# A change to a kernel

A Trainium2 kernel in raw Bass. Each change is traced through the code before it is run; then its result is given, and at the end why.

## The inputs

From the reference program:

~~~python
kernel_name = 'mk_perceiver_d2_seqx_r4_e5e5e0'
~~~

The reference program's inputs, by name, type and shape:

~~~text
x: float32 [32, 64, 256]
ctx_512: float32 [32, 256, 128]
L0_xattn_Wq: float32 [256, 256]
L0_xattn_Wkv: float32 [512, 128]
L0_xattn_Wo: float32 [256, 256]
L0_attn_w_attn: float32 [256, 768]
L0_attn_b_attn: float32 [768]
L0_attn_w_proj: float32 [256, 256]
L0_attn_b_proj: float32 [256]
L0_ffn_w_gate: float32 [1024, 256]
L0_ffn_w_up: float32 [1024, 256]
L0_ffn_w_down: float32 [256, 1024]
L1_xattn_Wq: float32 [256, 256]
L1_xattn_bq: float32 [256]
L1_xattn_Wk: float32 [128, 256]
L1_xattn_bk: float32 [256]
L1_xattn_Wv: float32 [128, 256]
L1_xattn_bv: float32 [256]
L1_attn_W: float32 [768, 256]
L1_attn_b: float32 [768]
L1_ffn_gate_w: float32 [32, 256]
L1_ffn_gate_bias: float32 [32]
L1_ffn_expert_gate: float32 [32, 128, 256]
L1_ffn_expert_up: float32 [32, 128, 256]
L1_ffn_expert_down: float32 [32, 256, 128]
L1_ffn_shared_gate: float32 [256, 256]
L1_ffn_shared_up: float32 [256, 256]
L1_ffn_shared_down: float32 [256, 256]
~~~

## The kernel

This version passes the check below. Parts that the changes do not touch are left out, as marked.

~~~python
import concourse.bass as bass
from concourse import mybir
from contextlib import ExitStack
F32 = mybir.dt.float32
F32R = mybir.dt.float32r
BF16 = mybir.dt.bfloat16
ALU = mybir.AluOpType
ACT = mybir.ActivationFunctionType
AX = mybir.AxisListType
P = 128
BATCH, SEQ, DIM = 32, 64, 256
CTX, CDIM = 256, 128
HEADS = 16
HD = DIM // HEADS
TOK = BATCH * SEQ
NPAIR = TOK // P
HALF = 2
# ... lines 18 to 22 left out
SCALE = float(HD) ** -0.5
NEG = -1e30
GIVEN = {}
def given(s):
    return GIVEN.get(s.name, 0)
# ... lines 28 to 37 left out
def pipeline(eng, body, once=None):
# ... lines 39 to 62 left out
def build(nc, io, out, stages=6):
    with ExitStack() as ctx:
        def sb(name, shape, dt=F32):
            return ctx.enter_context(nc.sbuf_tensor(name, list(shape), dt))
        credits = {"tensor": [], "vector": [], "scalar": [], "gpsimd": []}
        def sem(name, credit=0, by=None):
            s = ctx.enter_context(nc.semaphore(name))
            if credit:
                GIVEN[s.name] = credit
                credits[by].append(s)
            return s
        ps = ctx.enter_context(nc.psum_tensor("ps", [P, 8, 512], F32))
        X = sb("X", [P, NPAIR, DIM])
        ident = sb("ident", [P, P])
        headmask = sb("headmask", [P, 8])
        oddmask = sb("oddmask", [P, 2])
        causal = sb("causal", [P, SEQ])
# ... lines 80 to 87 left out
        hT = sb("hT", [P, 2, HALF, P])
# ... lines 89 to 97 left out
        s_half = sem("s_half")
# ... lines 99 to 118 left out
        const_loads = [
            (ident, io["c_ident"]), (wq1, cin(io["wq1"])), (headmask, io["c_headmask"]),
            (wkv1, io["wkv1"]), (oddmask, io["c_oddmask"]), (wo1, cin(io["wo1"])), (ones, io["c_ones"]),
        ]
        late_loads = [
            (causal, io["c_causal"]),
# ... lines 125 to 133 left out
        def ln_dve(eng, n, i, u, between=None):
# ... lines 135 to 146 left out
            eng.nop(nofuse=True)
            eng.bn_aggr(lnmv[:, u, :], lnstat[:, u, :]).then_inc(ln_mv, 1)
        def ln_dve2(eng, n, i, u, reader=None, _=0):
# ... lines 150 to 153 left out
            eng.tensor_scalar(h[:, u, :], X[:, i, :], lnmv[:, u, 0:1], lnrs[:, u, :],
                              ALU.subtract, ALU.mult).then_inc(ln_h, 1)
        def ln_pool(eng, n, i, u):
            b = NPAIR * n
            eng.wait_ge(ln_mv, b + i + 1)
            eng.tensor_tensor(lneps[:, u, :], lnmv[:, u, 1:2], epsc[:, :], ALU.add).then_inc(ln_eps, 1)
            eng.wait_ge(ln_eps, b + i + 1)
            eng.tensor_tensor(lnrs[:, u, :], lneps[:, u, :], mhalf[:, :], ALU.pow).then_inc(ln_rs, 1)
        def transpose2(eng, dst, src):
            for c in range(HALF):
                ins = eng.transpose(dst[:, c * P:(c + 1) * P], src[:, c * P:(c + 1) * P], ident[:, :])
            return ins
        def ln_pe(eng, n, i, u, bank):
            eng.wait_ge(ln_h, NPAIR * n + i + 1)
            transpose2(eng, ps[:, bank, :], h[:, u, :]).then_inc(ln_T, 1)
        def ln_act(eng, n, i, u, bank, readers=None):
            eng.wait_ge(ln_T, given(ln_T) + lnt[n] + i + 1)
# ... lines 171 to 177 stand in the diff
                xin = io["x"].rearrange("(n p) d -> p n d", p=P)
                sp.dma_start(X[:, 0:2, :], xin[:, 0:2, :]).then_inc(s_x0, 16)
                for dst, src in const_loads:
                    sp.dma_start(dst[:], src).then_inc(s_const, 16)
            @block.vector
            def _(eng):
# ... lines 184 to 189 stand in the diff
            credits[name].clear()
        env = dict(locals())
        number = [0]
        def local(*layers):
            with ExitStack() as stack:
# ... lines 195 to 197 left out
                for layer, *args in layers:
                    layer(nc, ctx, env, *args)
# ... lines 200 to 218 left out
def cross_heads(nc, ctx, env):
    g = env
    sb, sem, ps, X, io = g["sb"], g["sem"], g["ps"], g["X"], g["io"]
    ident, headmask, oddmask, hT = g["ident"], g["headmask"], g["oddmask"], g["hT"]
# ... lines 223 to 225 left out
    wq, wkv, wo = g["wq1"], g["wkv1"], g["wo1"]
# ... lines 227 to 230 left out
    Qs = sb("Qs", [P, 2, HALF, P])
    Qh = sb("Qh", [P, 2, HALF, P], F32R); Ql = sb("Ql", [P, HALF, P])
    Qbh = sb("Qbh", [P, 2, HALF, 2, 8 * SEQ], F32R)
    Qbl = sb("Qbl", [P, 2, HALF, 2, 8 * SEQ], F32R)
    KTh = sb("KTh", [P, 2, HALF, 2 * CTX], F32R); KTl = sb("KTl", [P, 2, HALF, 2 * CTX], F32R)
    V = sb("V", [P, 2, 4, DIM])
    Pr = sb("Pr", [P, 4, 2, CTX])
    PT = sb("PT", [P, 2, 2, 2, P])
    mx = sb("mx", [P, 3, 2])
    den = sb("den", [P, 2, 2, HALF, 4])
    rden = sb("rden", [P, HALF, 4, 2])
    Oe = sb("Oe", [P, 2 * HALF, SEQ])
    OT = sb("OT", [P, 2, 2 * HALF, SEQ])
    On = sb("On", [P, 2, DIM])
    OnT = sb("OnT", [P, 2, HALF, P])
# ... lines 246 to 248 left out
    absw = sb("absw3", [P, 2 * INNER]); part = sb("part3", [P, 3])
    wq3, wsc, wrs, ones = g["wq3"], g["wsc"], g["wrs"], g["ones"]
    SB = [0, 1, 2, 0, 1, 2, 0, 1]
    TB = [3, 4]
    OB = 5
# ... lines 254 to 267 left out
    s_const, s_half, s_w1, s_x = g["s_const"], g["s_half"], g["s_w1"], g["s_x"]
    all_consts = 16 * len(g["const_loads"])
    order = [(half, b, s) for half in range(HALF) for b in range(2) for s in range(2)]
    with nc.Block() as block:
# ... lines 272 to 290 left out
        def _(eng):
            g["give"](eng, "tensor")
            eng.wait_ge(s_const, all_consts)
            def scores(i, u, k):
                half, b, s = order[k]
                if k % 4 == 0:
                    eng.wait_ge(c_qbd, given(c_qbd) + 8 * i + 4 * half + 4)
                    eng.wait_ge(c_ke, 2 * i + half + 1)
                eng.wait_ge(c_exp, given(c_exp) + prev_use(SB, i, k))
                for pl in range(2):
                    p = 2 * s + pl
                    out = ps[:, SB[k], pl * CTX:(pl + 1) * CTX]
                    qh, ql = (q[:, u, half, b, p * P:(p + 1) * P] for q in (Qbh, Qbl))
                    kh, kl = (q[:, u, half, b * CTX:(b + 1) * CTX] for q in (KTh, KTl))
# ... lines 305 to 308 left out
            def turn(i, u, k):
                eng.wait_ge(c_exp, given(c_exp) + NS * i + k + 1)
                eng.wait_ge(c_te, given(c_te) + NS * i + k - 1)
                for pl in range(2):
                    for kt in range(2):
                        ins = eng.transpose(ps[:, TB[k % 2], (2 * pl + kt) * P:(2 * pl + kt + 1) * P],
                                            Pr[:, k % 4, pl, kt * P:(kt + 1) * P], ident[:, :])
                ins.then_inc(c_t, 1)
            def pv(i, u, k):
                half, b, s = order[k]
# ... lines 319 to 322 left out
                r = 2 * half + b
                for pl in range(2):
                    p = 2 * s + pl
                    for kt in range(2):
                        ins = eng.matmul(ps[32 * p:32 * p + 32, OB, r * P:(r + 1) * P],
                                         V[:, u, 2 * b + kt, half * P + 32 * p:half * P + 32 * p + 32],
                                         PT[:, k % 2, pl, kt, :], start=(kt == 0), stop=(kt == 1),
                                         tile_position=(0, 32 * p))
                ins.then_inc(c_pv, 1)
            def qproj(i, u):
                eng.wait_ge(ln_hT, i + 1)
                for m in range(HALF):
# ... lines 335 to 338 left out
            def kproj(i, u, m, ld):
# ... lines 340 to 347 left out
                out, w = ps[:, (FA, FB)[m], :], slice(m * P, (m + 1) * P)
# ... lines 349 to 351 left out
            def vproj(i, u, m):
# ... lines 353 to 356 left out
                for t in range(2):
                    out, c = ps[:, FA, t * DIM:(t + 1) * DIM], slice((2 * m + t) * P, (2 * m + t + 1) * P)
# ... lines 359 to 368 left out
            def tail2(t, u):
                eng.wait_ge(c_on, t + 1)
                transpose2(eng, ps[:, FB, :], On[:, u, :]).then_inc(c_t2, 1)
            def tail3(t, u):
                eng.wait_ge(c_t2e, given(c_t2e) + t + 1)
                for c in range(HALF):
                    ins = eng.matmul(ps[:, FB, 0:DIM], OnT[:, u, c, :], wo[:, c, :],
                                     start=(c == 0), stop=(c == 1))
                ins.then_inc(c_wo, 1)
            def body(i, u, front, mid, tail, ld):
                v = 1 - u
                def step(k):
# ... lines 381 to 386 left out
                    if mid and k >= 3:
                        pv(i, u, k - 3)
                    elif tail and k < 3:
                        pv(i - 1, v, NS - 3 + k)
# ... lines 391 to 417 left out
            def weight_sums():
                eng.wait_ge(q_part, 3)
                eng.wait_ge(c_ke, 4)
                eng.matmul(ps[:, FB, 0:3], ones[:, :], part[:, :], start=True, stop=True).then_inc(q_sum, 1)
# ... lines 422 to 424 left out
        def _(eng):
            g["give"](eng, "vector")
            def rowmax(i, k):
                eng.wait_ge(c_s, given(c_s) + NS * i + k + 1)
                eng.tensor_reduce(mx[:, SB[k], :], ps[:, SB[k], :].rearrange("p (a n) -> p a n", a=2),
                                  AX.X, ALU.max, negate=True).then_inc(c_max, 1)
            def turned(i, k):
                eng.wait_ge(c_t, given(c_t) + NS * i + k + 1)
                eng.wait_ge(c_pv, given(c_pv) + NS * i + k - 1)
                eng.tensor_copy(PT[:, k % 2, :, :, :], ps[:, TB[k % 2], :]).then_inc(c_te, 1)
# ... lines 435 to 438 left out
            def o_out(i, u):
                eng.wait_ge(c_pv, given(c_pv) + NS * i + NS)
                eng.wait_ge(c_t1, given(c_t1) + i - 1)
                O = ps[:, OB, :].rearrange("p (r e q) -> p r e q", r=2 * HALF, e=2)
                eng.tensor_scalar(Oe[:, :, :], O[:, :, 0, :], oddmask[:, 0:1], None,
                                  ALU.mult).then_inc(c_o1, 1)
                eng.wait_ge(c_o1, i + 1)
                eng.scalar_tensor_tensor(out=OT[:, u, :, :], in0=O[:, :, 1, :], scalar=oddmask[:, 1:2],
                                         in1=Oe[:, :, :], op0=ALU.mult, op1=ALU.add).then_inc(c_o2, 1)
            def denominators(t, u):
                eng.wait_ge(c_exp, given(c_exp) + NS * (t + 1))
                for b in range(2):
                    for e in range(2):
                        eng.reciprocal(rden[64 * b:64 * b + 64, :, :, e],
                                       den[64 * e:64 * e + 64, u, b, :, :]).then_inc(c_rd, 1)
            def normalise(t, u):
# ... lines 455 to 457 left out
                eng.tensor_tensor(On[:, u, :].rearrange("p (h d) -> p h d", d=HD),
                                  ps[:, FB, 0:DIM].rearrange("p (h d) -> p h d", d=HD),
                                  rden[:, :, :, :].rearrange("p a b c -> p (a b c)").unsqueeze(2)
                                  .to_broadcast([P, HEADS, HD]), ALU.mult).then_inc(c_on, 1)
            def add_x(t):
                eng.wait_ge(c_wo, given(c_wo) + t + 1)
                eng.tensor_tensor(X[:, t, :], ps[:, FB, 0:DIM], X[:, t, :], ALU.add).then_inc(s_xdone, 1)
            def quantise(t):
                at = bass.ds(QW * t, QW) if not isinstance(t, int) else slice(QW * t, QW * (t + 1))
# ... lines 467 to 472 left out
                eng.nop(nofuse=True)
                for n in range(3):
                    eng.tensor_scalar(rounded[:, n, :], flat[n][:, at], wrs[:, n:n + 1], ROUND, ALU.mult,
                                      ALU.add).then_inc(q_r, 1)
# ... lines 477 to 521 left out
            def weight_scales():
                eng.wait_ge(q_sum, 1)
                eng.tensor_scalar(wsc[:, :], ps[:, FB, 0:3], 1.0 / (DIM * INNER), 1e-5, ALU.mult,
                                  ALU.max).then_inc(q_sc, 1)
                eng.wait_ge(q_sc, 1)
                eng.reciprocal(wrs[:, :], wsc[:, :]).then_inc(q_rs, 1)
# ... lines 528 to 530 left out
            for n in (2, 5):
                eng.tensor_scalar(g["bqs"][n][:, :], g["bqk"][n][:, 0:2], SCALE, None, ALU.mult)
            eng.tensor_copy(g["identb"][:, :], ident[:, :])
        @block.scalar
        def _(eng):
            g["give"](eng, "scalar")
            def exps(i, u, k):
                half, b, s = order[k]
                eng.wait_ge(c_max, NS * i + k + 1)
                eng.wait_ge(c_t, given(c_t) + NS * i + k - 3)
                if k == 0:
                    eng.wait_ge(c_rd, given(c_rd) + 4 * (i - 1))
                for pl in range(2):
                    ins = eng.activation(Pr[:, k % 4, pl, :], ps[:, SB[k], pl * CTX:(pl + 1) * CTX], ACT.Exp,
                                         bias=mx[:, SB[k], pl:pl + 1],
                                         accum_out=den[:, u, b, half, 2 * s + pl:2 * s + pl + 1])
                ins.then_inc(c_exp, 1)
            def q_out(i, u):
# ... lines 549 to 551 left out
                eng.activation(Qs[:, u, :, :], ps[:, FA, 0:DIM], ACT.Copy, scale=SCALE).then_inc(c_qe, 1)
# ... lines 553 to 560 left out
            def v_out(i, u, m):
                eng.wait_ge(c_v, given(c_v) + 2 * i + m + 1)
                eng.wait_ge(c_pv, given(c_pv) + NS * (i - 1))
                eng.activation(V[:, u, 2 * m:2 * m + 2, :], ps[:, FA, :],
# ... lines 565 to 569 left out
            def weight_part(n):
# ... lines 571 to 573 left out
                eng.activation(absw[:, :], raw3[n][:, :, :].rearrange("p c n -> p (c n)"), ACT.Abs,
                               accum_out=part[:, n:n + 1]).then_inc(q_part, 1)
            def body(i, u, front, mid, tail, ld):
                v = 1 - u
                def ex(*ks):
                    if mid:
                        for k in ks:
                            exps(i, u, k)
# ... lines 582 to 615 left out
        def _(eng):
            g["give"](eng, "gpsimd")
            eng.wait_ge(s_half, 2)
# ... lines 619 to 625 left out
            def spread(i, u):
                eng.wait_ge(c_qe, i + 1)
                eng.wait_ge(c_qbd, given(c_qbd) + 8 * i)
                eng.tensor_tensor(Ql[:, :, :], Qs[:, u, :, :], Qh[:, u, :, :].bitcast(F32),
# ... lines 630 to 632 left out
                for half in range(HALF):
                    for src, dst in ((Qh[:, u, :, :].bitcast(F32), Qbh), (Ql[:, :, :], Qbl)):
                        for b in range(2):
                            eng.tensor_tensor(
                                dst[:, u, half, b, :].rearrange("p (j q) -> p j q", q=SEQ),
                                src[:, half, b * SEQ:(b + 1) * SEQ].unsqueeze(1).to_broadcast([P, 8, SEQ]),
                                headmask[:, :].unsqueeze(2).to_broadcast([P, 8, SEQ]),
                                ALU.mult).then_inc(c_qbd, 1)
# ... lines 641 to 648 left out
def self_heads(nc, ctx, env, layer):
    g = env
    sb, sem, ps, X = g["sb"], g["sem"], g["ps"], g["X"]
    ident, headmask, causal, hT = g["ident"], g["headmask"], g["causal"], g["hT"]
# ... lines 653 to 655 left out
    w, bqk, bv = g["wqkv"][layer], g["bqk"][layer], g["bv"][layer]
    proj = layer == 2
    bqs = g["bqs"][layer]
    wproj, bproj = g["wproj"], g["bproj"]
    L = layer - 1
    base = NPAIR * L
# ... lines 662 to 674 stand in the diff
    xb = sb("xb", [P, 2, DIM])
    x_st, x_mv, x_eps, x_rs, x_mean = (g["x_" + k] for k in ("st", "mv", "eps", "rs", "mean"))
# ... lines 677 to 686 stand in the diff
        else:
            GIVEN[g["a_" + name].name] = credit + per_pair[name] * NPAIR
        return g["a_" + name]
# ... lines 690 to 698 stand in the diff
        @block.tensor
        def _(eng):
            g["give"](eng, "tensor")
            def scores(i, u, k):
# ... lines 703 to 729 stand in the diff
                eng.wait_ge(a_qe, given(a_qe) + 2 * i)
                for m in (2, 3, 0, 1):
                    for c in range(2):
                        ins = eng.matmul(ps[:, FQ, m * P:(m + 1) * P], w[:, c, m * P:(m + 1) * P],
                                         hT[:, u, c, :], start=(c == 0), stop=(c == 1))
                ins.then_inc(a_qk, 1)
            def vproj(i, u):
                eng.wait_ge(a_ve, given(a_ve) + 4 * i)
                for c in range(2):
                    ins = eng.matmul(ps[:, FA, DIM:2 * DIM], hT[:, u, c, :], w[:, c, 2 * DIM:3 * DIM],
# ... lines 740 to 746 stand in the diff
                eng.wait_ge(s_xdone, given(s_xdone) + base + t)
                for c in range(HALF):
                    ins = eng.matmul(ps[:, FB, DIM:2 * DIM], OnT[:, u, c, :], wproj[:, c, :],
                                     start=(c == 0), stop=(c == 1))
                ins.then_inc(a_wo, 1)
            def body(i, u, front, mid, tail, late, ld):
# ... lines 753 to 759 left out
                if tail:
                    pv(i - 1, v, 1)
# ... lines 762 to 770 left out
                if mid:
                    pv(i, u, 0)
                if tail and proj:
                    tail3(i - 1, v)
            long_pipeline(eng, body)
        @block.vector
        def _(eng):
# ... lines 778 to 787 stand in the diff
                eng.wait_ge(a_v, given(a_v) + i + 1)
                eng.wait_ge(a_pv, given(a_pv) + 2 * (i - 1))
                for b in range(2):
                    r = slice(SEQ * b, SEQ * (b + 1))
                    for e in range(2):
                        eng.tensor_tensor(
                            V[SEQ * e:SEQ * (e + 1), u, :, b, HD * e:HD * (e + 1)],
                            ps[r, FA, DIM:2 * DIM].rearrange("p (n e d) -> p n e d", e=2, d=HD)[:, :, e, :],
# ... lines 796 to 817 stand in the diff
                    eng.wait_ge(a_xb, given(a_xb) + t + 1)
# ... lines 819 to 825 stand in the diff
                eng.nop(nofuse=True)
                eng.bn_stats(nst[:, u, :], X[:, t, :]).then_inc(x_st, 1)
            def next_mean(t, u):
                eng.wait_ge(x_st, t + 1)
                eng.wait_ge(x_rs, given(x_rs) + t - 1)
                eng.nop(nofuse=True)
# ... lines 832 to 858 left out
                    next_keep(i - 2, u)
                if front:
                    v_out(i + 1, v)
            long_pipeline(eng, body)
# ... lines 863 to 879 stand in the diff
                eng.activation(PT[:, k, :, :], ps[:, TB[k], :], ACT.Copy).then_inc(a_te, 1)
            def qk_out(i, u):
                eng.wait_ge(a_qk, given(a_qk) + i + 1)
                eng.wait_ge(a_kbd, given(a_kbd) + 4 * (i - 1))
                for m in range(2):
                    eng.activation(KT[:, u, m, :], ps[:, FQ, (2 + m) * P:(3 + m) * P], ACT.Identity,
                                   bias=bqk[:, 2 + m:3 + m]).then_inc(a_ke, 1)
                eng.wait_ge(a_s, given(a_s) + 2 * (i - 1))
                for m in range(2):
                    eng.activation(Qs[:, u, m, :], ps[:, FQ, m * P:(m + 1) * P], ACT.Identity,
                                   bias=bqs[:, m:m + 1], scale=SCALE).then_inc(a_qe, 1)
# ... lines 891 to 894 left out
            def body(i, u, front, mid, tail, late, ld):
                v = 1 - u
                if tail:
                    turned(i - 1, 1)
                if front:
                    if not known(i, 1):
# ... lines 901 to 929 stand in the diff
                eng.tensor_tensor(neps[:, u, :], nmv[:, u, 1:2], g["epsc"][:, :], ALU.add).then_inc(x_eps, 1)
                eng.wait_ge(x_eps, t + 1)
                eng.tensor_tensor(g["rs6"][:, bass.ds(t, 1)], neps[:, u, :], g["mhalf"][:, :],
                                  ALU.pow).then_inc(x_rs, 1)
            def body(i, u, front, mid, tail, late, ld):
                v = 1 - u
                if front and not opening(i):
                    ln_pool(eng, L, i + 1, v)
                elif closing(i) and proj:
# ... lines 939 to 950 stand in the diff
def quantised_ffn(nc, ctx, env):
    g = env
    sb, sem, ps, X = g["sb"], g["sem"], g["ps"], g["X"]
    ln_dve, ln_dve2, ln_pool = g["ln_dve"], g["ln_dve2"], g["ln_pool"]
# ... lines 955 to 961 left out
    r = sb("r3", [P, 2, DIM]); xq = sb("xq3", [P, 2, DIM], BF16); xqT = sb("xqT3", [P, 2, HALF, P], BF16)
# ... lines 963 to 965 left out
    GB, UB = [0, 2], [1, 3]
    XT, AT, OB = 4, 5, 6
# ... lines 968 to 974 left out
    with nc.Block() as block:
        @block.tensor
        def _(eng):
            g["give"](eng, "tensor")
            def xt(i, u):
# ... lines 980 to 983 left out
                for c in range(HALF):
                    ins = eng.transpose(out[:, c * P:(c + 1) * P], xq[:, u, c * P:(c + 1) * P], identb[:, :])
                ins.then_inc(f_xt, 1)
            def gu(i, u):
                eng.wait_ge(f_xte, i + 1)
                for q in range(2):
                    eng.wait_ge(f_sg, given(f_sg) + 2 * (i - 1) + q + 1)
                    for c in range(HALF):
# ... lines 992 to 995 left out
                    for c in range(HALF):
# ... lines 997 to 1006 left out
            def down(t, u):
                eng.wait_ge(f_ate, given(f_ate) + t + 1)
                eng.wait_ge(s_xdone, given(s_xdone) + base + t)
                for c in range(8):
                    ins = eng.matmul(ps[:, OB, 0:DIM], aqT[:, u, c, :], wd[:, c, :], start=(c == 0), stop=(c == 7))
# ... lines 1012 to 1024 left out
        def _(eng):
# ... lines 1026 to 1028 left out
            def front1(i, u):
# ... lines 1030 to 1033 left out
                eng.tensor_scalar(ac[:, u, :], am[:, u, :], 1e-5, 1.0 / 127.0, ALU.max, ALU.mult).then_inc(f_ac, 1)
                eng.wait_ge(f_ac, i + 1)
                eng.reciprocal(sc[:, u, :], ac[:, u, :]).then_inc(f_sc, 1)
                eng.wait_ge(f_sg, given(f_sg) + 2 * (i - 1))
                eng.tensor_scalar(dq[:, u, :], wsc[:, :], ac[:, u, :], None, ALU.mult).then_inc(f_dq, 1)
            def mul(i, u, q):
# ... lines 1040 to 1043 left out
                eng.scalar_tensor_tensor(out=a[:, u, q * 512:(q + 1) * 512], in0=ps[:, UB[q], :],
                                         scalar=dq[:, u, 1:2], in1=sg[:, u, q * 512:(q + 1) * 512],
                                         op0=ALU.mult, op1=ALU.mult).then_inc(f_a, 1)
            def amax2(i, u):
# ... lines 1048 to 1051 left out
                eng.tensor_scalar(ac2[:, u, :], am2[:, u, :], 1e-5, 1.0 / 127.0, ALU.max, ALU.mult).then_inc(f_ac2, 1)
                eng.wait_ge(f_ac2, i + 1)
                eng.reciprocal(sc2[:, u, :], ac2[:, u, :]).then_inc(f_sc2, 1)
                eng.tensor_scalar(dq2[:, u, :], wsc[:, 2:3], ac2[:, u, :], None, ALU.mult).then_inc(f_dq2, 1)
            def add_x(t, u):
                eng.wait_ge(f_o, given(f_o) + t + 1)
                eng.wait_ge(f_dq2, t + 1)
                eng.scalar_tensor_tensor(out=X[:, t, :], in0=ps[:, OB, 0:DIM], scalar=dq2[:, u, :],
                                         in1=X[:, t, :], op0=ALU.mult, op1=ALU.add).then_inc(s_xdone, 1)
# ... lines 1061 to 1085 left out
        def _(eng):
# ... lines 1087 to 1094 left out
            def round2(i, u):
                eng.wait_ge(f_sc2, i + 1)
                eng.wait_ge(f_aq, given(f_aq) + i - 1)
                eng.activation(ar[:, u, :], a[:, u, :], ACT.Identity, bias=rnd[:, 0:1],
# ... lines 1099 to 1101 left out
                eng.activation(aq[:, u, :], ar[:, u, :], ACT.Identity, bias=rnd[:, 1:2]).then_inc(f_aq, 1)
# ... lines 1103 to 1125 left out
        def _(eng):
            g["give"](eng, "gpsimd")
            def round1(i, u):
                eng.wait_ge(f_sc, i + 1)
                eng.nop(nofuse=True)
                eng.tensor_scalar(r[:, u, :], h[:, u, :], sc[:, u, :], ROUND, ALU.mult, ALU.add).then_inc(f_r, 1)
                eng.wait_ge(f_r, given(f_r) + i + 1)
                eng.wait_ge(f_xt, given(f_xt) + i - 1)
                eng.nop(nofuse=True)
# ... lines 1135 to 1144 left out
def cross_single(nc, ctx, env):
    g = env
    sb, sem, ps, X, io = g["sb"], g["sem"], g["ps"], g["X"], g["io"]
# ... lines 1148 to 1154 left out
    QT = sb("QT4", [P, 2, HALF, P])
    KT = sb("KT4", [P, 2, HALF, 2 * CTX])
    V = sb("V4", [P, 2, 4, DIM])
    Pr = sb("Pr4", [P, 2, CTX]); PT = sb("PT4", [P, 2, 2, P])
    mx = sb("mx4", [P, 2, 1]); den = sb("den4", [P, 2, 1]); rd = sb("rd4", [P, 2, 1])
    L = 3
    base = NPAIR * L
    SB, TB, LQ, OB = [0, 1], 2, 3, [4, 5]
# ... lines 1163 to 1165 left out
    d_q = sem(n + "q"); d_qe = sem(n + "qe", 3, "scalar"); d_k = sem(n + "k", 3, "tensor"); d_ke = sem(n + "ke", 3, "scalar")
    d_v = sem(n + "v", 3, "tensor"); d_ve = sem(n + "ve", 2, "vector"); d_s = sem(n + "s", 2, "tensor")
    d_max = sem(n + "max"); d_exp = sem(n + "exp", 2, "scalar"); d_t = sem(n + "t", 2, "tensor")
    d_w = sem(n + "w"); d_cxh = sem(n + "cxh"); d_cxl = sem(n + "cxl", 2, "gpsimd")
    d_te = sem(n + "te", 2, "scalar"); d_o = sem(n + "o", 2, "tensor"); d_rd = sem(n + "rd", 2, "vector")
    with nc.Block() as block:
# ... lines 1172 to 1181 left out
        def _(eng):
            g["give"](eng, "tensor")
            def qproj(i, u):
                eng.wait_ge(ln_hT, g["lnt"][L] + i + 1)
                for m in range(HALF):
# ... lines 1187 to 1190 left out
            def kproj(i, u, m, ld):
# ... lines 1192 to 1198 left out
                out, w = ps[:, (FA, FB)[m], :], slice(m * P, (m + 1) * P)
# ... lines 1200 to 1211 left out
            def scores(i, u):
# ... lines 1213 to 1215 left out
                for b in range(2):
                    for c in range(HALF):
                        ins = eng.matmul(ps[64 * b:64 * b + 64, SB[u], 0:CTX], QT[:, u, c, 64 * b:64 * b + 64],
                                         KT[:, u, c, b * CTX:(b + 1) * CTX], start=(c == 0), stop=(c == 1),
                                         tile_position=(0, 64 * b))
# ... lines 1221 to 1228 left out
            def pv(i, u):
# ... lines 1230 to 1232 left out
                for b in range(2):
                    for kt in range(2):
                        ins = eng.matmul(ps[64 * b:64 * b + 64, OB[u], 0:DIM], PT[:, u, kt, 64 * b:64 * b + 64],
                                         V[:, u, 2 * b + kt, :], start=(kt == 0), stop=(kt == 1),
                                         tile_position=(0, 64 * b))
# ... lines 1238 to 1258 left out
        def _(eng):
            g["give"](eng, "vector")
            def rowmax(i, u):
                eng.wait_ge(d_s, given(d_s) + i + 1)
                eng.wait_ge(d_exp, given(d_exp) + i - 1)
                eng.tensor_reduce(mx[:, u, :], ps[:, SB[u], 0:CTX], AX.X, ALU.max, negate=True).then_inc(d_max, 1)
            def v_out(i, u, m):
                eng.wait_ge(d_v, given(d_v) + 2 * i + m + 1)
                eng.wait_ge(d_o, given(d_o) + i - 1)
                eng.tensor_tensor(V[:, u, 2 * m:2 * m + 2, :], ps[:, (FA, FB)[m], :].rearrange("p (t n) -> p t n", t=2),
                                  bv[:, :].unsqueeze(1).to_broadcast([P, 2, DIM]), ALU.add).then_inc(d_ve, 1)
            def add_x(i, u):
                eng.wait_ge(d_exp, given(d_exp) + i + 1)
                eng.reciprocal(rd[:, u, :], den[:, u, :]).then_inc(d_rd, 1)
                eng.wait_ge(d_rd, given(d_rd) + i + 1)
                eng.wait_ge(d_o, given(d_o) + i + 1)
                eng.scalar_tensor_tensor(out=X[:, i, :], in0=ps[:, OB[u], 0:DIM], scalar=rd[:, u, :],
                                         in1=X[:, i, :], op0=ALU.mult, op1=ALU.add).then_inc(s_xdone, 1)
# ... lines 1277 to 1298 left out
        def _(eng):
            g["give"](eng, "scalar")
            def q_out(i, u):
                eng.wait_ge(d_q, i + 1)
                eng.wait_ge(d_s, given(d_s) + i - 1)
                for m in range(HALF):
                    eng.activation(QT[:, u, m, :], ps[:, LQ, m * P:(m + 1) * P], ACT.Identity,
                                   bias=bqk[:, m:m + 1]).then_inc(d_qe, 1)
            def k_out(i, u, m):
                eng.wait_ge(d_k, given(d_k) + 2 * i + m + 1)
                eng.activation(KT[:, u, m, :], ps[:, (FA, FB)[m], :], ACT.Identity,
                               bias=bqk[:, 2 + m:3 + m]).then_inc(d_ke, 1)
# ... lines 1311 to 1314 left out
            def exps(i, u):
                eng.wait_ge(d_max, i + 1)
                eng.wait_ge(d_t, given(d_t) + i - 1)
                eng.wait_ge(d_rd, given(d_rd) + i - 1)
                eng.activation(Pr[:, u, :], ps[:, SB[u], 0:CTX], ACT.Exp, bias=mx[:, u, :],
                               accum_out=den[:, u, :]).then_inc(d_exp, 1)
            def turned(i, u):
                eng.wait_ge(d_t, given(d_t) + i + 1)
                eng.wait_ge(d_o, given(d_o) + i - 1)
                eng.activation(PT[:, u, :, :], ps[:, TB, 0:DIM], ACT.Copy).then_inc(d_te, 1)
# ... lines 1325 to 1367 left out
def router(nc, ctx, env):
    g = env
    sb, sem, ps, X, io = g["sb"], g["sem"], g["ps"], g["X"], g["io"]
# ... lines 1371 to 1391 left out
    before = 5 * NPAIR
# ... lines 1393 to 1440 left out
    def weights_turn(eng, half):
        eng.wait_ge(r_w, half + 1)
# ... lines 1443 to 1447 left out
    def copies_scores(eng):
# ... lines 1449 to 1452 left out
        def scores(half):
            eng.wait_ge(r_lb, half + 1)
            eng.activation(score[:, half * HP:(half + 1) * HP, :].rearrange("p t e -> p (t e)"),
                           ps[:, LB[half], 0:HP * EXPERTS], ACT.Sigmoid).then_inc(r_sc, 1)
# ... lines 1457 to 1467 left out
    def weights_out(eng, half):
        eng.wait_ge(r_t, half + 1)
        eng.activation(WT[:, half * HP * P:(half + 1) * HP * P].rearrange("e (b n) -> e b n", b=2),
                       ps[0:NE, 4:6, :], ACT.Copy).then_inc(r_wt, 1)
    def rows(eng):
        eng.memset(gs[:, :, :], NEG).then_inc(r_c, 1)
        eng.memset(W[:, :, 0:NE - EXPERTS], 1.0).then_inc(r_c, 1)
        with eng.Fori(0, NPAIR // QUAD) as j:
            for q in range(QUAD):
                t = QUAD * j + q
                eng.tensor_scalar(hn[:, t, :], X[:, t, :], mean[:, bass.ds(t, 1)], rs[:, bass.ds(t, 1)],
                                  ALU.subtract, ALU.mult).then_inc(ln_h, 1)
    def routing(eng, half, parts):
# ... lines 1481 to 1485 left out
        if 0 in parts:
            eng.wait_ge(r_sc, half + 1)
# ... lines 1488 to 1514 left out
        if 3 in parts:
# ... lines 1516 to 1521 left out
            eng.tensor_tensor(W[:, T, NE - EXPERTS:NE], msk[:, T, :],
                              tot[:, T, :].to_broadcast([P, HP, EXPERTS]), ALU.mult).then_inc(r_w, 1)
# ... lines 1524 to 1532 left out
    g["route"] = dict(load_first=load_first, transposes_logits=transposes_logits, weights_turn=weights_turn,
                      copies_scores=copies_scores, weights_out=weights_out, low_halves=low_halves, ready=ready,
                      rows=rows, routing=routing, r_wt=r_wt)
def experts(nc, ctx, env):
    g = env
    sb, sem, ps, X, io, out = g["sb"], g["sem"], g["ps"], g["X"], g["io"], g["out"]
# ... lines 1539 to 1547 left out
    GB, UB, OB = [0, 1], [2, 3], [[4, 5], [6, 7]]
# ... lines 1549 to 1560 left out
    def rows(i, n):
# ... lines 1562 to 1571 left out
    with nc.Block() as block:
        @block.sync
        def _(sp):
# ... lines 1575 to 1578 left out
            for s in range(SG):
                def body(e, E, u, ld):
# ... lines 1581 to 1588 left out
                    sp.dma_start(wb[:, u, :], src.to_broadcast([P, 2 * UT])).then_inc(m_wb[u], 16)
# ... lines 1590 to 1665 left out
        def _(eng):
            g["give"](eng, "scalar")
            for s in range(SG):
# ... lines 1669 to 1683 left out
                def body(e, E, u, ld):
# ... lines 1685 to 1696 left out
                    if s and known(e, 2) and e == 1:
                        eng.wait_ge(m_y, 8 * s)
                        eng.dma_start(rows(8 * (s - 1), 8), X[:, 8 * (s - 1):8 * s, :]).then_inc(m_out, 16)
# ... lines 1700 to 1706 left out
                for m in range(2):
                    for tt in range(2):
                        eng.activation(OT[:, 2 * m + tt, :], ps[:, OB[m][tt], :], ACT.Copy).then_inc(m_ot, 1)
        @block.vector
        def _(eng):
            g["give"](eng, "vector")
            for s in range(SG):
# ... lines 1714 to 1721 left out
                def mul(E, tt):
# ... lines 1723 to 1727 left out
                    eng.tensor_tensor(a[:, tt, :], sw[:, tt, :], ps[:, UB[tt], :], ALU.mult).then_inc(m_a, 1)
# ... lines 1729 to 1749 left out
                for q in range(4):
                    eng.wait_ge(m_tt, 4 * s + q + 1)
                    for r in range(2):
                        i = 8 * s + 2 * q + r
                        eng.tensor_tensor(X[:, i, :], ps[:, 4 + q, r * DIM:(r + 1) * DIM], X[:, i, :],
                                          ALU.add).then_inc(m_y, 1)
        @block.gpsimd
        def _(eng):
# ... lines 1758 to 1761 left out
            for s in range(SG):
                def body(e, E, u, ld):
                    if not known(E, 2):
                        eng.wait_ge(m_wb[u], 16 * (ld - 1))
                    for tt in range(2):
                        eng.wait_ge(m_sg, given(m_sg) + 2 * E + tt + 1)
                        eng.wait_ge(m_a, given(m_a) + 2 * (E - 1) + tt + 1)
                        eng.tensor_tensor(sw[:, tt, :], sg[:, tt, :], wb[:, u, tt * UT:(tt + 1) * UT],
                                          ALU.mult).then_inc(m_sw, 1)
                each_expert(eng, s, body)
def layout(inputs):
# ... lines 1773 to 1779 left out
    def part(name, at):
# ... lines 1781 to 1819 left out
~~~

## The check

Each version is built for the chip and then run in the instruction-level simulator with its race detector on. The run must end, and the outputs must be finite and agree with the reference within bounds. A version can fail by a data race, a semaphore race, a deadlock, NaN or inf, wrong values, a read of memory that it has not written, or a refusal by the build. The simulator fills memory that was never written with NaN and refuses most reads of bytes that still belong to an earlier tile. The race detector takes semaphore waits and drains, with what follows from them, as order. Queue order serves between TensorE's matmuls and transposes, except in the row-tile case below; on another engine it does not order a compute instruction's write after an earlier compute instruction's read, whatever the distance. It also counts as data races, when nothing orders them, two engines on one PSUM bank and 32-partition quadrant, reads included; two matmuls from different row tiles of one tiling mode into one bank and quadrant; and two Pool instructions in which different Q7 cores both read or both write the same 16 partitions, the cores being counted from each operand's start partition. A wait on an engine's compute instruction covers its earlier compute instructions. Most reads of SBUF or PSUM bytes last written under another tensor's name are refused, padding included.

## Change 1, to the kernel above

~~~diff
--- before.py
+++ after.py
@@ -171,7 +171,8 @@
             if readers is not None:
                 readers()
             eng.activation(hT[:, u, :, :], ps[:, bank, 0:DIM], ACT.Copy).then_inc(ln_hT, 1)
-        Vs = sb("Vs", [P, 2, HEADS // 2, 2, 2 * HD])
+        Vs = sb("Vs", [P, 2, HEADS // 2, 2, 2 * HD + 2])
+        mask4 = sb("mask4", [P, 4]); s_mask4 = sem("s_mask4")
         with nc.Block() as block:
             @block.sync
             def _(sp):
@@ -184,6 +185,10 @@
                 eng.memset(mhalf[:, :], -0.5).then_inc(s_half, 1)
                 eng.memset(epsc[:, :], EPS).then_inc(s_half, 1)
                 eng.memset(Vs[:, :, :, :, :].rearrange("p u n b c -> p (u n b c)"), 0.0).then_inc(s_half, 1)
+                eng.wait_ge(s_half, 3)
+                for e in range(2):
+                    eng.memset(Vs[SEQ * e:SEQ * (e + 1), :, :, :, 2 * HD + e].rearrange("p u n b -> p (u n b)"),
+                               1.0).then_inc(s_half, 1)
         def give(eng, name):
             for s in credits[name]:
                 eng.sem_inc(s, given(s))
@@ -662,13 +667,13 @@
     HP = HEADS // 4
     Qs = sb("Qs", [P, 2, HALF, P])
     KT = sb("KT", [P, 2, HALF, P])
-    Kbd = sb("Kbd", [P, 2, HALF, 2, 8 * SEQ])
+    Kbd = sb("Kbd", [P, 2, HALF, 2, 4 * SEQ])
+    mask4, s_mask4 = g["mask4"], g["s_mask4"]
     V = g["Vs"]
     Sm = sb("Sm", [P, 2, 8 * SEQ])
     Pr = sb("Pr", [P, 2, 8 * SEQ])
     PT = sb("PT", [P, 2, HP, P])
     mx = sb("mx", [P, 2, 8])
-    den = sb("den", [P, 2, HEADS])
     rden = sb("rden", [P, HEADS])
     On = sb("On", [P, 2, DIM])
     OnT = sb("OnT", [P, 2, HALF, P])
@@ -677,10 +682,10 @@
     nst = sb("nst", [P, 2, 6]); nmv = sb("nmv", [P, 2, 2]); neps = sb("neps", [P, 2, 1])
     SB = [0, 1]
     TB = [2, 3]
-    OB = 4
+    OB, OW = 4, 2 * HD + 2
     FA, FQ, FB = 5, 6, 7
-    per_pair = {"qk": 1, "ke": 2, "qe": 2, "kbd": 4, "v": 1, "ve": 4, "s": 2, "m": 2, "max": 2, "exp": 4, "t": 2,
-                "te": 2, "pv": 2, "rd": 1, "on": 2, "t2": 1, "t2e": 1, "wo": 1, "xb": 1}
+    per_pair = {"qk": 1, "ke": 2, "qe": 2, "kbd": 4, "v": 1, "ve": 4, "s": 2, "m": 2, "max": 2, "sub": 2, "exp": 2, "t": 2,
+                "te": 2, "pv": 2, "rd": 1, "on": 1, "t2": 1, "t2e": 1, "wo": 1, "xb": 1}
     def counter(name, credit=0, by=None):
         if layer == 2:
             g["a_" + name] = sem("a_" + name, credit, by)
@@ -690,9 +695,9 @@
     a_qk = counter("qk"); a_ke = counter("ke"); a_qe = counter("qe"); a_kbd = counter("kbd", 4, "gpsimd")
     a_v = counter("v"); a_ve = counter("ve")
     a_s = counter("s", 2, "tensor"); a_m = counter("m", 2, "vector"); a_max = counter("max")
-    a_exp = counter("exp", 4, "scalar")
+    a_sub = counter("sub"); a_exp = counter("exp", 2, "scalar")
     a_t = counter("t", 2, "tensor"); a_te = counter("te", 2, "scalar"); a_pv = counter("pv", 2, "tensor")
-    a_rd = counter("rd", 1, "vector"); a_on = counter("on")
+    a_rd = counter("rd"); a_on = counter("on")
     a_t2 = counter("t2", 1, "tensor"); a_t2e = counter("t2e", 1, "scalar"); a_wo = counter("wo", 2, "tensor")
     a_xb = counter("xb")
     with nc.Block() as block:
@@ -703,27 +708,32 @@
                 if k == 0:
                     eng.wait_ge(a_qe, given(a_qe) + 2 * i + 2)
                 eng.wait_ge(a_kbd, given(a_kbd) + 4 * i + 2 * k + 2)
-                eng.wait_ge(a_m, given(a_m) + 2 * (i - 1) + k + 1)
+                eng.wait_ge(a_m, given(a_m) + 2 * i + k)
+                eng.nop(nofuse=True)
                 for b in range(2):
-                    ins = eng.matmul(ps[SEQ * b:SEQ * (b + 1), SB[k], :], Qs[:, u, k, SEQ * b:SEQ * (b + 1)],
-                                     Kbd[:, u, k, b, :], start=True, stop=True, tile_position=(0, SEQ * b))
+                    for r in range(2):
+                        rows = slice(64 * r, 64 * r + 64)
+                        ins = eng.matmul(ps[SEQ * b:SEQ * (b + 1), SB[r], 0:4 * SEQ],
+                                         Qs[rows, u, k, SEQ * b:SEQ * (b + 1)], Kbd[rows, u, k, b, :],
+                                         start=True, stop=True, tile_position=(64 * r, SEQ * b))
                 ins.then_inc(a_s, 1)
             def turn(i, u, k):
                 eng.wait_ge(a_te, given(a_te) + 2 * (i - 1) + k + 1)
+                eng.wait_ge(a_exp, given(a_exp) + 2 * i + k + 1)
                 for j in range(HP):
-                    if j % 2 == 0:
-                        eng.wait_ge(a_exp, given(a_exp) + 4 * i + 2 * k + j // 2 + 1)
                     ins = eng.transpose(ps[:, TB[k], j * P:(j + 1) * P], Pr[:, k, j * P:(j + 1) * P], ident[:, :])
                 ins.then_inc(a_t, 1)
             def pv(i, u, k):
                 if k == 0:
-                    eng.wait_ge(a_on, given(a_on) + 2 * i)
+                    eng.wait_ge(a_on, given(a_on) + i)
                     eng.wait_ge(a_ve, given(a_ve) + 4 * i + 4)
                 eng.wait_ge(a_te, given(a_te) + 2 * i + k + 1)
                 for j in range(HP):
                     n = HP * k + j
-                    ins = eng.matmul(ps[:, OB, SEQ * n:SEQ * (n + 1)], PT[:, k, j, :],
-                                     V[:, u, n, :, :].rearrange("p b c -> p (b c)"), start=True, stop=True)
+                    for b in range(2):
+                        q = slice(SEQ * b, SEQ * (b + 1))
+                        ins = eng.matmul(ps[q, OB, OW * n:OW * (n + 1)], PT[:, k, j, q], V[:, u, n, b, :],
+                                         start=True, stop=True, tile_position=(0, SEQ * b))
                 ins.then_inc(a_pv, 1)
             def qkproj(i, u):
                 eng.wait_ge(ln_hT, g["lnt"][L] + i + 1)
@@ -740,7 +750,7 @@
                                      start=(c == 0), stop=(c == 1))
                 ins.then_inc(a_v, 1)
             def tail2(t, u):
-                eng.wait_ge(a_on, given(a_on) + 2 * t + 2)
+                eng.wait_ge(a_on, given(a_on) + t + 1)
                 transpose2(eng, ps[:, FB, :], On[:, u, :]).then_inc(a_t2, 1)
             def tail3(t, u):
                 eng.wait_ge(a_t2e, given(a_t2e) + t + 1)
@@ -778,10 +788,13 @@
             g["give"](eng, "vector")
             def mask(i, k):
                 eng.wait_ge(a_s, given(a_s) + 2 * i + k + 1)
-                eng.wait_ge(a_exp, given(a_exp) + 4 * (i - 1) + 2 * k + 2)
+                eng.wait_ge(a_exp, given(a_exp) + 2 * (i - 1) + k + 1)
                 S = Sm[:, k, :].rearrange("p (h n) -> p h n", n=SEQ)
-                eng.tensor_tensor(S, ps[:, SB[k], :].rearrange("p (h n) -> p h n", n=SEQ),
-                                  causal[:, :].unsqueeze(1).to_broadcast([P, 8, SEQ]), ALU.add).then_inc(a_m, 1)
+                eng.tensor_tensor(Sm[:, k, :].rearrange("p (r h n) -> p r h n", r=2, n=SEQ),
+                                  ps[:, SB[0]:SB[0] + 2, 0:4 * SEQ].rearrange(
+                                      "p r (h n) -> p r h n", n=SEQ),
+                                  causal[:, :].unsqueeze(1).unsqueeze(1).to_broadcast([P, 2, 4, SEQ]),
+                                  ALU.add).then_inc(a_m, 1)
                 eng.wait_ge(a_m, given(a_m) + 2 * i + k + 1)
                 eng.tensor_reduce(mx[:, k, :], S, AX.X, ALU.max, negate=True).then_inc(a_max, 1)
             def v_out(i, u):
@@ -796,22 +809,20 @@
                             bv[r, :].rearrange("p (n e d) -> p n e d", e=2, d=HD)[:, :, e, :],
                             ALU.add).then_inc(a_ve, 1)
             def normalise(t, u):
-                eng.wait_ge(a_exp, given(a_exp) + 4 * t + 4)
-                eng.wait_ge(a_on, given(a_on) + 2 * t)
-                eng.reciprocal(rden[:, :], den[:, u, :]).then_inc(a_rd, 1)
+                eng.wait_ge(a_pv, given(a_pv) + 2 * t + 2)
+                eng.wait_ge(a_on, given(a_on) + t)
+                O = ps[:, OB, 0:8 * OW].rearrange("p (n c) -> p n c", c=OW)
+                eng.reciprocal(rden[:, :].rearrange("p (n e) -> p n e", e=2), O[:, :, 2 * HD:OW]).then_inc(a_rd, 1)
                 eng.wait_ge(a_rd, given(a_rd) + t + 1)
-                eng.wait_ge(a_pv, given(a_pv) + 2 * t + 2)
                 if proj:
                     eng.wait_ge(a_t2, given(a_t2) + t - 1)
                 else:
                     eng.wait_ge(s_xdone, given(s_xdone) + base + t - 1)
-                for b in range(2):
-                    r = slice(SEQ * b, SEQ * (b + 1))
-                    eng.tensor_tensor(
-                        On[r, u, :].rearrange("p (n e d) -> p n e d", e=2, d=HD),
-                        ps[r, OB, :].rearrange("p (n b e d) -> p n b e d", b=2, e=2, d=HD)[:, :, b, :, :],
-                        rden[r, :].rearrange("p (n e) -> p n e", e=2).unsqueeze(3).to_broadcast([SEQ, 8, 2, HD]),
-                        ALU.mult).then_inc(a_on, 1)
+                eng.tensor_tensor(
+                    On[:, u, :].rearrange("p (n e d) -> p n e d", e=2, d=HD),
+                    O[:, :, 0:2 * HD].rearrange("p n (e d) -> p n e d", d=HD),
+                    rden[:, :].rearrange("p (n e) -> p n e", e=2).unsqueeze(3).to_broadcast([P, 8, 2, HD]),
+                    ALU.mult).then_inc(a_on, 1)
             def add_x(t, u):
                 if proj:
                     eng.wait_ge(a_wo, given(a_wo) + t + 1)
@@ -819,7 +830,7 @@
                     eng.tensor_tensor(X[:, t, :], ps[:, FB, DIM:2 * DIM], xb[:, u, :],
                                       ALU.add).then_inc(s_xdone, 1)
                 else:
-                    eng.wait_ge(a_on, given(a_on) + 2 * t + 2)
+                    eng.wait_ge(a_on, given(a_on) + t + 1)
                     eng.tensor_tensor(X[:, t, :], On[:, u, :], X[:, t, :], ALU.add).then_inc(s_xdone, 1)
             def next_stats(t, u):
                 eng.wait_ge(s_xdone, given(s_xdone) + base + t + 1)
@@ -863,17 +874,10 @@
         @block.scalar
         def _(eng):
             g["give"](eng, "scalar")
-            def exps(i, u, k, part):
-                if part == 0:
-                    eng.wait_ge(a_max, given(a_max) + 2 * i + k + 1)
-                    eng.wait_ge(a_t, given(a_t) + 2 * (i - 1) + k + 1)
-                    if k == 0:
-                        eng.wait_ge(a_rd, given(a_rd) + i - 1)
-                for h in range(4 * part, 4 * part + 4):
-                    n = slice(SEQ * h, SEQ * (h + 1))
-                    ins = eng.activation(Pr[:, k, n], Sm[:, k, n], ACT.Exp, bias=mx[:, k, h:h + 1],
-                                         accum_out=den[:, u, 8 * k + h:8 * k + h + 1])
-                ins.then_inc(a_exp, 1)
+            def exps(i, k):
+                eng.wait_ge(a_sub, given(a_sub) + 2 * i + k + 1)
+                eng.wait_ge(a_t, given(a_t) + 2 * (i - 1) + k + 1)
+                eng.activation(Pr[:, k, :], Sm[:, k, :], ACT.Exp).then_inc(a_exp, 1)
             def turned(i, k):
                 eng.wait_ge(a_t, given(a_t) + 2 * i + k + 1)
                 eng.wait_ge(a_pv, given(a_pv) + 2 * (i - 1) + k + 1)
@@ -901,29 +905,35 @@
                         eng.wait_ge(a_v, given(a_v) + i)
                     ln_act(eng, L, i + 1, v, FA)
                 if mid:
-                    exps(i, u, 0, 0)
-                    exps(i, u, 0, 1)
+                    exps(i, 0)
                 if front:
                     qk_out(i + 1, v)
                 if mid:
                     turned(i, 0)
-                    exps(i, u, 1, 0)
                 if tail and proj:
                     ot_out(i - 1, v)
                 if mid:
-                    exps(i, u, 1, 1)
+                    exps(i, 1)
             long_pipeline(eng, body)
         @block.gpsimd
         def _(eng):
             g["give"](eng, "gpsimd")
+            if layer == 2:
+                eng.tensor_tensor(mask4[:, :], headmask[:, 0:4], headmask[:, 4:8], ALU.add).then_inc(s_mask4, 1)
+            eng.wait_ge(s_mask4, 1)
+            def centre(i, k):
+                eng.wait_ge(a_max, given(a_max) + 2 * i + k + 1)
+                S = Sm[:, k, :].rearrange("p (h n) -> p h n", n=SEQ)
+                eng.tensor_tensor(S, S, mx[:, k, :].unsqueeze(2).to_broadcast([P, 8, SEQ]),
+                                  ALU.add).then_inc(a_sub, 1)
             def spread(i, u, half):
                 eng.wait_ge(a_ke, given(a_ke) + 2 * i + half + 1)
                 eng.wait_ge(a_s, given(a_s) + 2 * (i - 1))
                 for b in range(2):
                     eng.tensor_tensor(
                         Kbd[:, u, half, b, :].rearrange("p (j q) -> p j q", q=SEQ),
-                        KT[:, u, half, b * SEQ:(b + 1) * SEQ].unsqueeze(1).to_broadcast([P, 8, SEQ]),
-                        headmask[:, :].unsqueeze(2).to_broadcast([P, 8, SEQ]),
+                        KT[:, u, half, b * SEQ:(b + 1) * SEQ].unsqueeze(1).to_broadcast([P, 4, SEQ]),
+                        mask4[:, :].unsqueeze(2).to_broadcast([P, 4, SEQ]),
                         ALU.mult).then_inc(a_kbd, 1)
             def next_scale(t, u):
                 eng.wait_ge(x_mv, t + 1)
@@ -939,12 +949,15 @@
                     ln_pool(eng, L + 1, 0, v)
                 if mid:
                     spread(i, u, 1)
+                    centre(i, 0)
                 if tail and proj:
                     eng.wait_ge(a_wo, given(a_wo) + i - 2)
                     eng.wait_ge(s_xdone, given(s_xdone) + base + i - 2)
                     eng.tensor_tensor(xb[:, v, :], X[:, i - 1, :], bproj[:, :], ALU.add).then_inc(a_xb, 1)
                 if late and not proj:
                     next_scale(i - 2, u)
+                if mid:
+                    centre(i, 1)
                 if front:
                     spread(i + 1, v, 0)
             long_pipeline(eng, body)
~~~

### Trace

1. Hunks in order.
- Build: `Vs` gets 2 extra columns per block (34); new `mask4` and `s_mask4`.
- First vector block: a wait on `s_half` 3, then two memsets of ones into columns 32 and 33.
- self_heads buffers: `Kbd` halves to 4*SEQ; `den` goes; `OW`=34; `per_pair` has sub 2, exp 2, on 1; credits are exp 2, rd 0.
- PE: `scores` uses banks 0 and 1 for each k, in 64-row tiles; `turn` has one exp wait; `pv` splits by batch; `tail2` counts `a_on` once.
- DVE: `mask` reads both banks; `normalise` takes the denominators from bank 4; `add_x` recounts.
- ACT: one Exp per k without bias. Pool: `mask4` is built, `centre` subtracts the maximum, `spread` writes 4 slots.

2. `Vs`. Lines 184-186 are the mhalf, epsc and Vs memsets, each `.then_inc(s_half, 1)`, so `eng.wait_ge(s_half, 3)` is met and orders the ones after the zeros. Does the slice flatten? [p,u,n,b] has steps 544, 68, 34, so 32 elements at step 34: yes. For e=0, partitions 0-63 get column 32; for e=1, partitions 64-127 get column 33. Later `v_out` writes columns HD*e..HD*(e+1), within 0-31, so the ones survive both layers. The other halves of columns 32 and 33 hold zero. `wait_ge(s_half, 2)` on Pool still counts in-order DVE increments. All 34 columns are written before any read.

3. `mask4` is headmask[:,0:4]+headmask[:,4:8]. For partition p it is one at (p//16)%4. Pool writes it in layer 2 and waits `s_mask4` 1; layer 5 finds 1 already. Is headmask loaded? Pool's `spread` in cross_heads read it already in an earlier layer; the exact wait there is left out. The names reach `g` because `env = dict(locals())` comes later.

4. `scores` values. k=0: Qs[0:64] against Kbd[0:64] gives heads 0-3 in bank 0; Qs[64:128] gives heads 4-7 in bank 1, each 256 columns. `mask` flattens (r h n), so column 64*(4r+h) is head 4r+h, as before. Operands start at 0 or 64, outputs at 64b, and `tile_position=(64 * r, SEQ * b)` agrees with both, as the Trainium skill's TensorE page requires.

5. Can two row tiles meet in one bank? r=0 writes bank 0 only and r=1 bank 1 only, on partitions 64b; no. Does the single increment on the last matmul cover the r=0 matmul before it? The TensorE page says matmuls complete in program order even when tiles run concurrently, and a wait covers earlier instructions.

6. Reuse of banks 0 and 1. `given(a_m) + 2 * i + k`: i=0,k=0 wants 2, the credit. i=0,k=1 wants 3, mask(0,0). i=1,k=0 wants 4, mask(0,1). i=15,k=1 wants 33, mask(15,0). Every write follows the previous DVE read of both banks. In layer 5 `GIVEN` is 2+32=34, matching the 32 increments.

7. Is there a cycle from the stronger wait? scores(i,1) needs mask(i,0), which needs scores(i,0) and exps(i-1,0). exps(i-1,0) needs centre(i-1,0) and turn(i-2,0), all older. A cycle would need DVE to put normalise(i-1) ahead of mask(i,0) while PE puts scores(i,1) ahead of `pv(i - 1, v, 1)`. Both orders are in left-out lines 753-759 and 832-858; nothing printed shows that pairing.

8. Pool order in trip i: spread(i,1), centre(i,0), xb, next_scale(i-2), centre(i,1), spread(i+1,0). spread(i,1) comes before centre(i,0), so scores(i,1) has its keys. spread(i+1,0) wants a_ke from `qk_out(i + 1, v)`, which ACT issues after exps(i,0), whose centre(i,0) is earlier on Pool. centre(i,1) wants mask(i,1), which wants exps(i-1,1), the last ACT work of trip i-1. xb and next_scale wait on older pairs. First trip: exps(0,0) wants a_sub 1 and a_t 2-2+1=1, under the credit. No loop in the printed lines.

9. `Sm` and `mx` hazards. mask(i,k) waits `given(a_exp) + 2 * (i - 1) + k + 1`: i=0 wants 1 and 2 of credit 2; i=1 wants 3, 4, which are exps(0,0), exps(0,1). Each exp follows `a_sub`, so centre's reads of mx are behind it. centre waits `a_max`, issued by the reduce that reads Sm, so the in-place write follows that read. Both Pool operands start at partition 0, so each core keeps its own 16 partitions. Masked entries stay near -1e30 and exp gives 0. Exp without bias has the same form as the Sigmoid and Abs calls.

10. `mask` operand shapes: [P,2,4,64] for PSUM, causal and Sm; three free dims. The removed normalise likewise used [64,8,2,16]. One PSUM input only, and the advanced-details page lets one instruction read several banks.

11. `pv`. PT[:,k,j,q] is 128 keys (two heads) by 64 queries of batch b; V[:,u,n,b,:] is 34 wide. Head e's keys sit on partitions 64e, where value columns 16e and column 32+e are nonzero, so column 32+e is that head's sum. Offsets reach 34*8=272 of 512. Each matmul is its own start/stop group, so clearing of written bits loses no partial sum. All 128 partitions of the 272 columns are written. Row position is always 0 with K=128.

12. `normalise`. The reciprocal waits `a_pv` 2t+2, so bank 4 is finished; on PE, pv(i,0) waits `given(a_on) + i`, which is normalise(i-1) and its reads. rden is rewritten only after `a_on` t. `a_rd` t+1 orders the read of rden. On[:,u,:] (n e d) keeps head order 2n+e, and the broadcast matches. tail2 and add_x want t+1, one increment per pair; per_pair on 1 agrees in layer 5 (16), rd 16, sub 32, exp 2+32=34.

13. Removed `a_rd` wait in exps guarded den, which is gone. `turn` waits exp 2i+k+1 before reading Pr; exps waits a_t 2(i-1)+k+1 before rewriting it. Both close. Space falls: Kbd loses 8 KiB per partition, while Vs grows 256 bytes.

14. Weighing: the riskiest new access is the pair of 64-row score tiles into banks 0 and 1, closed by `SB[r]` with `given(a_m) + 2 * i + k`. The remaining doubt is the hidden body order in step 7, where a deadlock could arise. The forecast is a pass.

Verdict before the run: it passes the check (chance of passing: 77 in 100).

### Result

The version passed the check. It also gave the right result on a Trainium2 chip.

## Why change 1 passed

A near version failed with a data race:

~~~text
PsumBankConflict: PSUM bank conflict (core 0): PE WRITE(ps) and the earlier DVE READ(ps) both use PSUM bank 0, partitions 0-31, and nothing orders them: the earlier instruction is DVE instruction #803 and engine PE is only synchronized with DVE instructions through #801.
Prior Instruction I-2758 : DVE TensorTensor wait:S[a_exp]>=31 out=[dt.float32@Sm_2_set:[[1024, 128], [1, 512]]] in=[dt.float32@ps_set:[[4096, 128], [512, 2], [1, 256]], dt.float32@causal_set:[[64, 128], [0, 2], [0, 4], [1, 64]]] op=AluOpType.add  update:S[a_m]++1
[cut]
~~~

From that version to this one:

~~~diff
--- before.py
+++ after.py
@@ -709,9 +709,10 @@
                     eng.wait_ge(a_qe, given(a_qe) + 2 * i + 2)
                 eng.wait_ge(a_kbd, given(a_kbd) + 4 * i + 2 * k + 2)
-                eng.wait_ge(a_m, given(a_m) + 2 * (i - 1) + k + 1)
+                eng.wait_ge(a_m, given(a_m) + 2 * i + k)
+                eng.nop(nofuse=True)
                 for b in range(2):
                     for r in range(2):
                         rows = slice(64 * r, 64 * r + 64)
-                        ins = eng.matmul(ps[SEQ * b:SEQ * (b + 1), SB[r], 4 * SEQ * k:4 * SEQ * (k + 1)],
+                        ins = eng.matmul(ps[SEQ * b:SEQ * (b + 1), SB[r], 0:4 * SEQ],
                                          Qs[rows, u, k, SEQ * b:SEQ * (b + 1)], Kbd[rows, u, k, b, :],
                                          start=True, stop=True, tile_position=(64 * r, SEQ * b))
@@ -791,5 +792,5 @@
                 S = Sm[:, k, :].rearrange("p (h n) -> p h n", n=SEQ)
                 eng.tensor_tensor(Sm[:, k, :].rearrange("p (r h n) -> p r h n", r=2, n=SEQ),
-                                  ps[:, SB[0]:SB[0] + 2, 4 * SEQ * k:4 * SEQ * (k + 1)].rearrange(
+                                  ps[:, SB[0]:SB[0] + 2, 0:4 * SEQ].rearrange(
                                       "p r (h n) -> p r h n", n=SEQ),
                                   causal[:, :].unsqueeze(1).unsqueeze(1).to_broadcast([P, 2, 4, SEQ]),
~~~

The easiest place to break was the reuse of PSUM banks 0 and 1. After the change each `scores` call writes both banks (`SB[r]` for r in 0, 1), and each `mask` call reads both (`ps[:, SB[0]:SB[0] + 2, 0:4 * SEQ]`). So scores k must follow the mask just before it, not the one a pair earlier.

`eng.wait_ge(a_m, given(a_m) + 2 * i + k)` does that. With credit 2, i=0, k=1 asks for 3, which mask(0,0) gives; i=1, k=0 asks for 4, mask(0,1).

The near version kept `2 * (i - 1) + k + 1`, one lower, and gave k=0 and k=1 separate columns, `4 * SEQ * k`. Disjoint columns do not help: the checker, like the PSUM page, counts a conflict by bank and 32-partition quadrant. Its message shows that: PE writes bank 0, partitions 0-31, while DVE #803, the TensorTensor reading two 256-column runs in two banks, is unordered, and PE is synchronized only through #801. The message does not say which instruction #801 is; `wait:S[a_exp]>=31` recounts, with credit 2, to mask(15,0). Within a call, each row tile keeps its own bank.

The trace in hindsight. The forecast was right. Step 6 decided it: waits of 2, 3, 4 and 33 recount correctly; 2 is the credit, and each of the others is reached only by the preceding mask add. Step 5 closes the row-tile risk. Step 2's counts hold: blocks of 34 columns, and 32 ones per partition. Step 13's figures hold: `Kbd` falls from 16 KiB to 8 KiB, and `Vs` grows 2*8*2*2*4 = 256 bytes. Step 8 lists xb and next_scale(i-2) in one trip without their guards: the code runs xb only under `tail and proj` and next_scale only under `late and not proj`, so never both in one layer. It also leaves out the `ln_pool` calls at the head of the Pool body. Neither omission makes its printed waits wrong. Step 7 rested on left-out body orders; the run settles that open deadlock doubt. Step 3's headmask wait was also unseen, and the pass settles it in the simulator.

To carry over. When a change makes each matmul group write PSUM banks that formerly alternated, recount the reuse wait against the latest reader of every bank it now touches, since disjoint columns in one bank and quadrant do not separate engines.
